# A change to a kernel

A Trainium2 kernel in raw Bass. Each change is traced through the code before it is run; then its result is given, and at the end why.

## The inputs

From the reference program:

~~~python
kernel_name = 'mk_decoder_preln_d2_seqx_r8_99a5a8'
~~~

The reference program's inputs, by name, type and shape:

~~~text
x: float32 [4, 256, 256]
ctx_2048: float32 [4, 256, 256]
itok_BxS_13_99985: int32 [4, 256]
L0_attn_Wqkv: float32 [256, 768]
L0_attn_Wo: float32 [256, 256]
L0_ffn_Wg: float32 [16, 256]
L0_ffn_W1: float32 [16, 176, 256]
L0_ffn_W3: float32 [16, 176, 256]
L0_ffn_W2: float32 [16, 256, 176]
L0_ffn_Ws1: float32 [352, 256]
L0_ffn_Ws3: float32 [352, 256]
L0_ffn_Ws2: float32 [256, 352]
L1_attn_w_qkv: float32 [768, 256]
L1_attn_w_proj: float32 [256, 256]
L1_ffn_w_gate: float32 [1024, 256]
L1_ffn_w_up: float32 [1024, 256]
L1_ffn_w_down: float32 [256, 1024]
L1_ffn_ln_weight: float32 [1024]
~~~

## The kernel

This version passes the check below. Parts that the changes do not touch are left out, as marked.

~~~python
from contextlib import ExitStack
import numpy as np
import concourse.bass as bass
from concourse import mybir
ALU = mybir.AluOpType
ACT = mybir.ActivationFunctionType
AX = mybir.AxisListType
F32 = mybir.dt.float32
F16 = mybir.dt.float16
BF16 = mybir.dt.bfloat16
I32 = mybir.dt.int32
U32 = mybir.dt.uint32
RADD = bass.bass_isa.ReduceOp.add
RMAX = bass.bass_isa.ReduceOp.max
P = 128
B, S, D = 4, 256, 256
T = B * S
KT = D // P
JT = S // P
H, HD = 16, 16
# ... lines 21 to 34 left out
ROUND = 12582912.0
# ... lines 36 to 40 left out
ITS = 2 * B
# ... lines 42 to 81 left out
def turn_bank(it):
    return 0 if it == ITS - 1 else 7
# ... lines 84 to 122 left out
        self.sem, self.per = sem, per
    def at(self, turn, k):
        return turn * self.per + k
def decoder(nc, x, tok, w0, wg, ctxT, w1, w3, w2, tern, lnw, const, ident16, sel0, out):
    ctx = ExitStack()
    with ctx:
        cursor = [-(-nc.sbuf_base // 32) * 32]
        def sb(name, shape, dt, at=None):
            size = int(np.prod(shape[1:])) * {F32: 4, F16: 2, BF16: 2, I32: 4}[dt]
            if at is None:
                at = cursor[0]
                cursor[0] += -(-size // 32) * 32
            t = nc.alloc_sbuf_tensor_at(name, shape, dt, offset=at)
            assert at + size <= nc.sbuf_usable_end, (name, at + size)
            return t
        def sig(name, per=1):
            return Signal(ctx.enter_context(nc.semaphore(name)), per)
        xs = sb("xs", [P, 2 * B, D], F32)
# ... lines 141 to 146 left out
        half = sb("half", [P, 11], F32)
# ... lines 148 to 169 left out
        sels = sb("sels", [P, MOE_PAD], F16)
        yah = sb("yah", [P, 3, KT, S], F16)
        yal = sb("yal", [P, 3, KT, S], F16)
        qTs, kTs = zip(*[(sb(f"qT{n}", [P, H // 2, S], F16), sb(f"kT{n}", [P, H // 2, S], F16)) for n in range(2)])
        pk0 = sb("pk0", [P, 2, 2, 512], F32)
        pk1e = sb("pk1e", [P, 2, 512], F32)
        qst = sb("qst", [P, JT, H, 64], F16)
        kst = sb("kst", [P, JT, H, 64], F16)
        vts = [sb(f"vt{n}", [P, JT, H, 32], F32) for n in range(2)]
        st = sb("st", [P, 2, JT, 6], F32)
# ... lines 180 to 185 stand in the diff
        yTl = sb("yTl", [P, KT, S], F16)
        ra_at = cursor[0]
        rA = sb("rA", [P, 512], F32)
        rB = sb("rB", [P, 512], F32)
        rr_at = cursor[0]
        rr = sb("rr", [P, JT, 512], F32)
        pk1o = sb("pk1o", [P, 2, 512], F32)
        pk1 = (pk1e, pk1o)
        nmx = sb("nmx", [P, JT, H], F32)
        mtok = sb("mtok", [P, JT, 2, 64], BF16)
# ... lines 196 to 243 left out
        cs, cq, ce, cm = [sb(name, [P, B, KT, D], F32, at=w_at + n * 2 * W_COLS + free_at)
                          for n, name in enumerate(("cs", "cq", "ce", "cm"))]
# ... lines 246 to 263 left out
        ps = ctx.enter_context(nc.psum_tensor("ps", [P, 8, 512], F32))
# ... lines 265 to 286 left out
        k_const = sig("k_const")
        w0_hi = sig("w0_hi")
        w0_lo = sig("w0_lo")
        c_amax = sig("c_amax")
        c_all = sig("c_all")
        c_done = sig("c_done")
        c_hi = sig("c_hi")
        c_lo = sig("c_lo")
        t_ok = sig("t_ok")
        stats = sig("stats")
        moments = sig("moments")
# ... lines 298 to 303 stand in the diff
        fT = sig("fT")
        f_hi = sig("f_hi")
        f_lo = sig("f_lo")
        qkv_ok = sig("qkv_ok", 2)
        rope_ok = sig("rope_ok", 2)
        qk_hi = sig("qk_hi", 2)
        v_ok = sig("v_ok", 2)
        qk_st = sig("qk_st", 2)
        st_T = sig("st_T", 4)
        st_a = sig("st_a", 2)
        st_d = sig("st_d", 2)
# ... lines 315 to 329 left out
        q_ok = sig("q_ok")
# ... lines 331 to 371 left out
        fr_T = sig("fr_T")
        fr_ev = sig("fr_ev")
        block = ctx.enter_context(nc.Block())
        x_v = x.rearrange("b (j p) d -> p b j d", p=P)
        out_v = out.rearrange("b (j p) d -> p b j d", p=P)
        xb = xs[:, :, :].rearrange("p (b j) d -> p b j d", b=B)
        order = [("head", 0), ("head", 1)]
        for it in range(ITS):
            order += [("router", it - 1)] * (1 <= it <= B)
            order += [("ffn", 0), ("ffn", 1)] * (it == ITS - 1)
# ... lines 382 to 387 stand in the diff
            order += [("output", it) if it < B else ("tail", it - B)]
        f_turn = {key: n for n, key in enumerate(order)}
        order = []
        for it in range(ITS):
            order += [("head", it + 1)] * (B <= it + 1 < ITS) + [("context", it) if it < B else ("output", it - B)]
        q_turn = {key: n for n, key in enumerate(order)}
        order = []
        for it in range(ITS - 1):
            order += [("head", it + 1)] * (it + 1 >= B) + [("output", it - B)] * (it >= B)
        order += [("ffn", 0), ("ffn", 1), ("output", B - 1), ("ffn", 2), ("ffn", 3)]
        r_turn = {key: n for n, key in enumerate(order)}
# ... lines 399 to 421 left out
            sp.dma_start(cd[:, :, :, :], ctxT).then_inc(d_cd.sem, 16)
            sp.dma_start(lnwb[:, :], lnw[None, :].to_broadcast([P, INNER])).then_inc(d_lnw.sem, 16)
            with sp.Fori(0, B) as b:
                sp.wait_ge(f_add.sem, 2 * b + 2)
                sp.dma_start(out_v[:, bass.ds(b, 1)], xb[:, bass.ds(b, 1)]).then_inc(d_out.sem, 16)
            sp.wait_ge(d_out.sem, 16 * B)
        @block.gpsimd
        def _(g):
            def rsqrt_ln(kind, b):
                ln = ln_turn[kind, b]
# ... lines 432 to 438 stand in the diff
                g.wait_ge(wst_hi.sem, q + 1)
                _, high, low = slice_of(q)
                for a in range(0, W_SLICE, LOW_PIECE):
                    cols = slice(a, a + LOW_PIECE)
                    last = g.tensor_tensor(low[:, cols], stage[:, q % STAGES, cols], high[:, cols], ALU.subtract)
                last.then_inc(wst_lo.sem, 1)
            def limited(it, n):
                for par in range(2):
                    g.wait_ge(p_ok.sem, p_ok.at(it, 2 * n + par + 1))
                    part = pk1[n // 3][:, par, :].rearrange("p (h q) -> p h q", q=P) if n % 3 == 0 else \
# ... lines 449 to 456 left out
            def ternary(n):
# ... lines 458 to 460 left out
                if n == 0:
                    g.tensor_scalar(wms[:, 0:1], wsc[:, 0:1], 1.0 / (QKV * D), 1e-5, ALU.mult, ALU.max)
                    stepped(g.tensor_scalar(wms[:, 1:2], aall[:, 2:3], 1.0 / (D * D), 1e-5, ALU.mult, ALU.max))
                else:
                    stepped(g.tensor_scalar(wms[:, n + 1:n + 2], wsc[:, 0:1], 1.0 / (INNER * D), 1e-5, ALU.mult, ALU.max))
                ks = slice(0, 2) if n == 0 else slice(n + 1, n + 2)
                g.tensor_tensor(winv[:, ks], wms[:, ks], half[:, 2:2 + ks.stop - ks.start], ALU.pow).then_inc(t_scale.sem, 1)
# ... lines 468 to 470 left out
                for a, z, k in parts:
                    last = g.tensor_scalar(w[:, a:z], w[:, a:z], winv[:, k:k + 1], ROUND, ALU.mult, ALU.add)
# ... lines 473 to 477 left out
                g.tensor_scalar(wt0[:, :] if n == 0 else wt[:, n - 1, :], w, -ROUND, 1.0, ALU.add, ALU.mult).then_inc(tern_q.sem, 1)
            def products(t, c):
# ... lines 480 to 485 left out
                g.tensor_tensor(fw[:, j, c * 512:(c + 1) * 512], fh[:, j, c * 512:(c + 1) * 512],
                                lnwb[:, c * 512:(c + 1) * 512], ALU.mult).then_inc(f_w.sem, 1)
            def inverse_root(t):
                j = t % 2
                g.wait_ge(f_sq.sem, t + 1)
                stepped(g.tensor_tensor(sse[:, j:j + 1], ssq[:, j:j + 1], half[:, 10:11], ALU.add))
                g.tensor_tensor(rms[:, j:j + 1], sse[:, j:j + 1], half[:, 0:1], ALU.pow).then_inc(f_p.sem, 1)
# ... lines 493 to 502 left out
            def cleared():
                g.memset(half[:, 0:2], -0.5)
                g.memset(half[:, 2:8], -1.0)
                g.memset(half[:, 8:10], LN_EPS)
                g.memset(half[:, 10:11], RMS_EPS)
# ... lines 508 to 526 left out
            rsqrt_ln("head", 0)
            context_maximum()
            context_split()
            rsqrt_ln("head", 1)
            for q in range(6):
                split_lo(q)
            rsqrt_ln("context", 0)
            rsqrt_ln("head", 2)
            split_lo(6)
            rsqrt_ln("router", 0)
# ... lines 537 to 540 left out
            rsqrt_ln("context", 1)
            rsqrt_ln("head", 3)
            rsqrt_ln("router", 1)
# ... lines 544 to 552 left out
            rsqrt_ln("context", 2)
            limited(3, 0)
            rsqrt_ln("head", 4)
            rsqrt_ln("router", 2)
# ... lines 557 to 563 left out
            rsqrt_ln("context", 3)
            limited(4, 0)
            rsqrt_ln("head", 5)
            rsqrt_ln("router", 3)
# ... lines 568 to 575 left out
            rsqrt_ln("tail", 0)
            limited(5, 0)
            rsqrt_ln("head", 6)
# ... lines 579 to 586 left out
            rsqrt_ln("tail", 1)
            limited(6, 0)
            rsqrt_ln("head", 7)
# ... lines 590 to 597 left out
            rsqrt_ln("tail", 2)
# ... lines 599 to 602 left out
            rsqrt_ln("tail", 3)
# ... lines 604 to 628 left out
        def _(pe):
            def turn32(src, ready, value, bank=7):
                pe.wait_ge(ready, value)
                for kt in range(KT):
                    for j in range(JT):
                        mm = pe.transpose(ps[:, bank, kt * S + j * P:kt * S + (j + 1) * P],
                                          src[:, j, kt * P:(kt + 1) * P], ident)
                mm.then_inc(fT.sem, 1)
            def awake(bank, count):
                for _ in range(count):
                    pe.matmul(ps[:, bank, :], idb[:, :], selh[:, 0:4, :], start=True, stop=True, skip_group_check=True)
            def awake_first(bank, count):
                pe.wait_ge(k_pool.sem, 1)
                for _ in range(count):
                    pe.matmul(ps[:, bank, 0:2 * P], ctk[:, 0, :], ctk[:, :, :], start=True, stop=True, skip_group_check=True)
            def turn16(src, ready, value, bank=7):
                pe.wait_ge(ready.sem, value)
                for kt in range(KT):
                    for j in range(JT):
                        mm = pe.transpose(bank16(bank)[:, kt * S + j * P:kt * S + (j + 1) * P],
                                          src[:, j, kt * P:(kt + 1) * P], id16[:, :])
                mm.then_inc(q_T.sem, 1)
            def three(out_ap, lh, ll, rh, rl):
                terms = [(lh, rh), (lh, rl), (ll, rh)]
                for n, (a, c) in enumerate(terms):
# ... lines 654 to 677 left out
            def scores_max(it, n):
# ... lines 679 to 692 left out
                elif n >= 3:
                    pe.wait_ge(mx_ok.sem, mx_ok.at(it, 2 * (n - 3) + 2))
                elif n < 2 and it:
                    pe.wait_ge(p_ok.sem, p_ok.at(it - 1, 10 + 2 * n))
                elif n == 2 and it:
# ... lines 698 to 701 left out
                for par in range(2):
                    bank = ps[:, first + par, :].rearrange("p (h k) -> p h k", k=width)
                    pe.matmul(bank[:, :, width - P:width], idb[:, :], mask_qk[:, 0:len(tiles), :],
                              start=True, stop=False, skip_group_check=True)
                for i, h in enumerate(tiles):
# ... lines 707 to 726 left out
            def scores_exp(it, n):
# ... lines 728 to 733 left out
                elif it == ITS - 1 and n == 1:
                    pe.wait_ge(f_lo.sem, f_turn["tail", B - 2] + 1)
# ... lines 736 to 738 left out
                for par in range(2):
                    if is_limited(it):
                        break
                    bank = ps[:, first + par, :].rearrange("p (h q) -> p h q", q=width)
                    pe.matmul(bank[:, :, 0:P], idb[:, :], mask_kq[:, 0:len(tiles), :],
                              start=True, stop=False, skip_group_check=True)
                for i, h in enumerate(tiles):
                    for part in range(2):
                        for par in range(2):
                            r = 64 * par
                            dst = ps[:, first + par, i * width:(i + 1) * width]
                            if part == 0:
                                pe.matmul(dst, selh[r:r + 48, h + par, :], mT[r:r + 48, q0:S],
                                          start=(is_limited(it) and i == 0), stop=False, skip_group_check=True)
                            else:
                                mm = pe.matmul(dst, kT[r:r + 48, h // 2, kt * P:(kt + 1) * P],
# ... lines 755 to 780 left out
            def back(it, h):
# ... lines 782 to 784 left out
                elif not is_mixed(it) and it:
                    pe.wait_ge(lg_d.sem, it)
                for grp in range(2):
                    for j in range(JT):
                        mm = pe.transpose(ps[:, back_bank(it), grp * S + j * P:grp * S + (j + 1) * P],
                                          oTs[:, grp, j * P:(j + 1) * P], ident)
                mm.then_inc(oo_ps.sem, 1)
            def first_turn(it):
                if it == ITS:
                    return
                if 1 < it <= B + 1:
                    pe.wait_ge(x_ok.sem, 2 * (it - 1))
                elif it > B + 1:
                    pe.wait_ge(f_lo.sem, f_turn["tail", it - B - 2] + 1)
# ... lines 799 to 805 stand in the diff
                    turn16(qh, hq_ok, it - B + 1)
            def project(it, j):
                if it == ITS:
                    return
                if j == 0:
                    pe.wait_ge(f_lo.sem if it < B else q_ev.sem, (f_turn if it < B else q_turn)["head", it] + 1)
                    if it == 0:
                        pe.wait_ge(w0_lo.sem, 1)
                    if it == B:
                        pe.wait_ge(tern_q.sem, 1)
                else:
# ... lines 817 to 820 left out
                for bank, a, z in ((6, 0, 512), (7, 512, QKV)):
                    if it < B:
                        mm = three(ps[:, bank, 0:z - a], lh, ll, lambda kt: W(w0h, kt, a, z), lambda kt: W(w0l, kt, a, z))
                    else:
                        for kt in range(KT):
                            mm = pe.matmul(ps[:, bank, 0:z - a], lh(kt), wt0[:, kt * QKV + a:kt * QKV + z],
                                           start=(kt == 0), stop=(kt == 1))
                mm.then_inc(qkv_ok.sem, 1)
            def router_turned(it):
                pe.wait_ge(ctk_ok.sem, it)
                if not is_mixed(it):
                    pe.wait_ge(mx_ok.sem, mx_ok.at(it + 1, 12))
                for j in range(JT):
# ... lines 834 to 840 stand in the diff
                for j in range(JT):
                    rows = slice(j * P, (j + 1) * P)
                    mm = three(ps[:, back_bank(b + 1), j * E0:(j + 1) * E0],
                               lambda kt: yah[:, s, kt, rows], lambda kt: yal[:, s, kt, rows],
                               lambda kt: WG(w0h, kt), lambda kt: WG(w0l, kt))
                mm.then_inc(lg_ok.sem, 1)
            def gate(n):
                kind, b, p = pair_of(n)
                turn = n - ALL_MOE
                if n == 0:
# ... lines 851 to 855 left out
                elif turn < 2:
                    pe.wait_ge(e_hc.sem, ALL_MOE)
                elif turn == 2:
# ... lines 859 to 863 left out
                if p == 0:
                    pe.wait_ge(f_lo.sem, f_turn["router" if kind == "moe" else "tail", b] + 1)
# ... lines 866 to 872 left out
            def first_product(n, which, bank, ready):
                kind, b, p = pair_of(n)
                s = slot_of(kind, b)
                for par in range(tiles_of(n)):
                    for m, (a, c) in enumerate(((0, 0), (0, 1), (1, 0))):
                        for kt in range(KT):
                            w = (wh, wl)[a][which][:, kt * MOE_PAD + (2 * p + par) * P:kt * MOE_PAD + (2 * p + par + 1) * P] \
                                if kind == "moe" else (ch, cl)[a][:, p, kt, par * P:(par + 1) * P]
                            mm = pe.matmul(ps[:, bank, par * S:(par + 1) * S], w, (yah, yal)[c][:, s, kt, :],
# ... lines 882 to 893 left out
            def down(n):
                kind, b, p = pair_of(n)
                last = tiles_of(n) - 1
                if kind == "moe":
# ... lines 898 to 900 left out
                    bank, first, final = 1, p == 0, n + 1 == pairs_upto(kind, b)
                    terms = [(hh[:, n % 2], w2h), (hh[:, n % 2], w2l), (hl[:, n % 2], w2h)]
                else:
# ... lines 904 to 906 left out
                    bank, first, final = gate_bank(n), True, True
                    terms = [(hs[:, n % 3], None)]
                for par in range(last + 1):
                    for j in range(JT):
                        for m, (inner, w) in enumerate(terms):
                            w = cd[:, p, par, :] if w is None else w[:, (2 * p + par) * D:(2 * p + par + 1) * D]
                            mm = pe.matmul(ps[:, bank, j * D:(j + 1) * D],
# ... lines 914 to 933 left out
            def gate_up(t, c):
# ... lines 935 to 944 left out
                elif t == FFN_WIDE:
# ... lines 946 to 954 left out
            def rounded_turned(b):
                bank = rounded_bank(b)
# ... lines 957 to 960 left out
                for kt in range(KT):
                    for j in range(JT):
                        mm = pe.transpose(bank16(bank)[:, kt * S + j * P:kt * S + (j + 1) * P],
# ... lines 964 to 977 left out
            def ffn_down(t):
                if t:
                    pe.wait_ge(f_add.sem, t)
                if t == 2:
                    pe.wait_ge(f_lo.sem, f_turn["tail", B - 1] + 1)
# ... lines 983 to 987 left out
            def output_turned(it):
                turn32(o, o_ok.sem, o_ok.at(it, 2))
            def first_output(it):
                pe.wait_ge(f_lo.sem, f_turn["output", it] + 1)
# ... lines 992 to 997 left out
            def context_turned(it):
                turn16(qq, q_ok, it + 1)
            def context_products(it):
                if it == 0:
                    pe.wait_ge(c_done.sem, 1)
                pe.wait_ge(q_ev.sem, q_turn["context", it] + 1)
                for j in range(JT):
                    for kt in range(KT):
                        mm = pe.matmul(ps[:, 6 + j, kt * D:(kt + 1) * D], yTh[:, kt, j * P:(j + 1) * P],
                                       c8[:, it, kt, :], start=True, stop=True)
                mm.then_inc(xa_ok.sem, 1)
            def rounded_output_turned(it):
                turn16(qq, q_ok, it + 1, turn_bank(it))
            def ternary_output(it):
                pe.wait_ge(q_ev.sem, q_turn["output", it - B] + 1)
                for j in range(JT):
                    for kt in range(KT):
                        mm = pe.matmul(ps[:, out_bank(it), j * D:(j + 1) * D], yTh[:, kt, j * P:(j + 1) * P],
# ... lines 1016 to 1022 stand in the diff
                down_left(it - 1)
                gates(it, 0)
                if it == 1:
                    awake(1, 5)
                if it + 1 < B:
                    first_turn(it + 1)
                ups(it, 0)
                scores_exp(it, 1)
                outs(it, 0)
                if it + 1 < B:
# ... lines 1033 to 1249 left out
        def _(act):
            first_cols = KT * QKV
            def first_weights_high(part):
                cols = (slice(0, first_cols), slice(first_cols, 2080))[part]
                act.wait_ge((d_wqkv, d_w0)[part].sem, (16, 32)[part])
                act.activation(w0h[:, cols], w0s[:, cols], ACT.Copy).then_inc(w0_hi.sem, 1)
            def masks_made():
                act.wait_ge(d_c.sem, 16)
                act.activation(idb[:, :], ident, ACT.Copy)
                act.activation(mask_qk[:, :, :], cst[:, None, C_QK:C_QK + P].to_broadcast([P, 4, P]), ACT.Copy)
                act.activation(mask_kq[:, :, :], cst[:, None, C_KQ:C_KQ + P].to_broadcast([P, 4, P]), ACT.Copy)
                act.activation(selh[:, :, :], cst[:, C_SELH:C_SELH + H, None].to_broadcast([P, H, P]),
                               ACT.Copy).then_inc(k_const.sem, 1)
# ... lines 1263 to 1268 stand in the diff
            def output_high(it):
                split_hi("output", it, yTh[:, :, :])
            def rounded_rows(kind, b):
                src, dst, ready = {"head": (y, qh, hq_ok), "output": (o, qq, q_ok), "ffn": (y, qh, fr_ok)}[kind]
                act.wait_ge(r_sc.sem, r_turn[kind, b] + 1)
                if r_turn[kind, b]:
                    older, n = next(key for key in r_turn if r_turn[key] == r_turn[kind, b] - 1)
                    act.wait_ge({"head": hq_ok, "output": q_ok, "ffn": fr_ok}[older].sem,
                                {"head": n - B + 1, "output": n + B + 1, "ffn": n + 1}[older])
                for j in range(JT):
                    last = act.activation(qf[:, j, :], src[:, j, :], ACT.Copy, scale=sc[:, j:j + 1], bias=ROUND)
                last.then_inc(r_q.sem, 1)
                act.wait_ge(r_q.sem, r_turn[kind, b] + 1)
                act.activation(dst[:, :, :], qf[:, :, :], ACT.Copy, bias=-ROUND).then_inc(ready.sem, 1)
            def quantised(kind, b, bank=7):
                act.wait_ge(q_T.sem, q_turn[kind, b] + 1)
                act.activation(yTh[:, :, :], bank16(bank)[:, 0:KT * S].rearrange("p (k t) -> p k t", k=KT),
                               ACT.Copy).then_inc(q_ev.sem, 1)
            def experts_hi(kind, b, bank):
                older = last_read_of(kind, b)
                if older is not None and older[0] == "moe":
                    act.wait_ge(e_b.sem, pairs_upto(*older))
                elif older is not None:
                    act.wait_ge(e_a.sem, pairs_upto(*older))
                split_hi("router" if kind == "moe" else "tail", b, yah[:, slot_of(kind, b), :, :], bank)
            def stacks(it, j):
# ... lines 1295 to 1301 left out
                act.activation(vts[it % 2][:, j, :, 0:HD], ps[:, 7, 0:D].rearrange("p (h c) -> p h c", h=H), ACT.Copy,
                               scale=1.0 if it < B else scalh[:, it % 2, j:j + 1]).then_inc(v_ok.sem, 1)
# ... lines 1304 to 1330 left out
            def exponentials(it, n):
# ... lines 1332 to 1334 left out
                for par in range(2):
                    dst = pk1[n // 3][:, par, :] if n % 3 == 0 else pk0[:, n % 3 - 1, par, :]
                    act.activation(dst, ps[:, exp_bank(it, n) + par, :], ACT.Exp,
                                   scale=float(HD) ** -0.5).then_inc(p_ok.sem, 1)
            def first_turn(it):
                if it < B:
                    split_hi("head", it, yTh[:, :, :])
                elif it < ITS:
                    quantised("head", it)
# ... lines 1344 to 1355 left out
            def magnitudes(n):
                act.wait_ge(d_ts.sem, 16 * (n + 1))
                cuts = (0, 768, 1536, 2048) if n == 0 else (0, 1024, 2048)
                for i, (a, z) in enumerate(zip(cuts, cuts[1:])):
# ... lines 1360 to 1388 left out
            def silu(t, c):
# ... lines 1390 to 1392 left out
                act.activation(fs[:, j, c * 512:(c + 1) * 512], ps[:, ffn_banks(t, c)[0], :], ACT.Silu,
                               scale=gg[:, b % 2, 0, j:j + 1]).then_inc(f_sil.sem, 1)
            def squares(t):
                j = t % 2
                act.wait_ge(f_h.sem, f_h.at(t, 2))
                act.activation(fsq[:, j, :], fh[:, j, :], ACT.Square, scale=float(INNER) ** -0.5,
                               accum_out=ssq[:, j:j + 1]).then_inc(f_sq.sem, 1)
            def rounded(t):
# ... lines 1401 to 1404 left out
                for c in range(2):
                    act.activation(ff[:, j, c * 512:(c + 1) * 512], fw[:, j, c * 512:(c + 1) * 512], ACT.Copy,
                                   scale=gd[:, j:j + 1], bias=ROUND).then_inc(f_q.sem, 1)
            def down(t):
                for c in range(2):
                    act.wait_ge(f_qT.sem, f_qT.at(t, c + 1))
                    act.activation(fqT[:, t % 2, 4 * c:4 * c + 4, :],
                                   ps[:, FFN_TURN + c, :].rearrange("p (c t) -> p c t", c=4),
                                   ACT.Copy, bias=-ROUND).then_inc(f_ev.sem, 1)
            def phase_a(it):
                routes = 1 <= it <= B
                high_left(it - 1)
                exponentials(it, 0)
                sil(it, 0)
                if it + 1 < B:
                    first_turn(it + 1)
                exponentials(it, 1)
                if it + 1 >= B:
# ... lines 1423 to 1428 stand in the diff
                if it == 2:
                    magnitudes(0)
                if it < 2:
                    slices(9 * it)
                sil(it, 2)
                if routes:
                    router_exp(it - 1)
                exponentials(it, 3)
                turned(it, 0)
                stacks(it + 1, 0)
# ... lines 1439 to 1463 left out
            def phase_b0(it):
                sil(it, 7)
                output_high(it)
                if it == 0:
                    slices(6)
                sil(it, 8)
                quantised("context", it)
                if it == 0:
                    slices(7)
                    slices(8)
                sil(it, 9)
                if it:
                    router_turned(it - 1)
# ... lines 1477 to 1482 stand in the diff
                sil(it, 12)
            def phase_b1(it):
                b = it - B
                sil(it, 7)
                rounded_rows("output", b)
                quantised("output", b, turn_bank(it))
                sil(it, 8)
                sil(it, 9)
                if b == 0:
                    router_turned(it - 1)
                if it + 1 < ITS:
# ... lines 1494 to 1505 stand in the diff
            context_high()
            stacks(0, 0)
            stacks(0, 1)
            for u in range(2):
                turned_queries(0, u)
# ... lines 1511 to 1516 stand in the diff
            for it in range(B, ITS - 1):
                phase_a(it)
                phase_b1(it)
            last = ITS - 1
            rounded_rows("ffn", 0)
            exponentials(last, 0)
            exponentials(last, 1)
            exponentials(last, 2)
            sil(last, 0)
            exponentials(last, 3)
# ... lines 1527 to 1529 left out
            rounded_turned(0)
            turned(last, 1)
            silu(0, 0)
            rounded_rows("ffn", 1)
            rounded_turned(1)
            sil(last, 1)
            sil(last, 2)
            rounded_rows("output", B - 1)
            quantised("output", B - 1, turn_bank(last))
            sil(last, 3)
            silu(0, 1)
# ... lines 1541 to 1546 stand in the diff
            sil(ITS, 1)
            silu(2, 1)
            rounded(0)
            squares(1)
            squares(2)
            silu(3, 0)
            down(0)
            silu(3, 1)
            sil(ITS, 2)
            sil(ITS, 3)
            rounded(1)
# ... lines 1558 to 1588 left out
        def _(dve):
# ... lines 1590 to 1599 left out
            def to_e4m3_part(out16, src, e, m, part):
                if part == 0:
                    return TS(e.bitcast(U32), src.bitcast(U32), 0x7F800000, None, ALU.bitwise_and)
                if part == 1:
                    return TS(m, e, FP8_LEAST, FP8_ROUND, ALU.max, ALU.mult)
# ... lines 1605 to 1607 left out
            def moments_of(kind, b):
                ln = ln_turn[kind, b]
                if ln < 2:
                    dve.wait_ge((d_x, d_rest)[ln].sem, 16)
                for j in range(JT):
                    last = dve.bn_stats(st[:, ln % 2, j, :], tile_of(b % B, j))
                last.then_inc(stats.sem, 1)
                dve.wait_ge(stats.sem, ln + 1)
                for j in range(JT):
                    last = dve.bn_aggr(mv[:, ln % 2, j, :], st[:, ln % 2, j, :])
                last.then_inc(moments.sem, 1)
            def normalised(kind, b, dst=y, own=True):
                ln = ln_turn[kind, b]
                dve.wait_ge(rstd_ok.sem, ln + 1)
                if dst is y:
                    older = ("head", B) if (kind, b) == ("context", B - 1) else \
                        ("head", b - 1) if kind == "head" and b > B else \
                        (("head", ITS - 1) if b == 0 else ("ffn", b - 1)) if kind == "ffn" else None
                    if older:
                        dve.wait_ge(r_q.sem, r_turn[older] + 1)
                for j in range(JT):
                    last = TS(dst[:, j, :], tile_of(b % B, j), mv[:, ln % 2, j, 0:1], rstd[:, ln % 2, j:j + 1],
# ... lines 1630 to 1636 stand in the diff
                dve.wait_ge(d_c.sem, 16)
                dve.tensor_copy(gm[:, :, 4:12], cst[:, None, C_PAD:C_PAD + 8].to_broadcast([P, JT, 8]))
                dve.tensor_copy(mk[:, :, 16:20], cst[:, None, C_PAD:C_PAD + 4].to_broadcast([P, JT, 4]))
            def token_experts():
                dve.wait_ge(d_sel.sem, 32)
                dve.memset(tge[:, :, 0:1], 1.0)
                dve.memset(tge[:, :, E1:E1 + 1], 0.0)
                link(dve.tensor_copy(tkf[:, :], tki[:, :]))
                for e in range(1, E1):
                    last = TS(tge[:, :, e], tkf[:, :], float(e * (VOCAB // E1)), None, ALU.is_ge)
# ... lines 1647 to 1652 left out
            xj = lambda b: xs[:, 2 * b:2 * b + 2, :]
# ... lines 1654 to 1659 left out
            def context_scaled():
                dve.wait_ge(c_all.sem, 1)
                link(TS(cam[:, :], cam2[:, :], 1e-6, None, ALU.max))
                TS(csw[:, :, :, :].rearrange("p e k n -> p (e k n)"), cam[:, :], 1.0 / FP8_MAX, None, ALU.mult)
                link(dve.reciprocal(cri[:, :], cam[:, :]))
                link(TS(cam2[:, :], cri[:, :], FP8_MAX, None, ALU.mult))
                link(TT(blocks(cq), blocks(cs), cam2[:, :, None].to_broadcast([P, 16, P]), ALU.mult))
# ... lines 1667 to 1672 left out
            def split_lo(kind, b, dst, high, bank=7):
                dve.wait_ge(f_hi.sem, f_turn[kind, b] + 1)
                TT(dst, ps[:, bank, :].rearrange("p (k t) -> p k t", k=KT), high, ALU.subtract).then_inc(f_lo.sem, 1)
            def experts_lo(kind, b, bank):
                s = slot_of(kind, b)
                split_lo("router" if kind == "moe" else "tail", b, yal[:, s, :, :], yah[:, s, :, :], bank)
            def int8(kind, b, src, scales):
# ... lines 1680 to 1684 left out
                TS(sd[:, 0:2], sf[:, 0:2], 1.0 / 127.0, None, ALU.mult)
                link(dve.reciprocal(ri[:, 0:2], sf[:, 0:2]))
                for worth, w in scales:
                    TS(worth, sd[:, 0:2], wms[:, w:w + 1], None, ALU.mult)
                TS(sc[:, 0:2], ri[:, 0:2], 127.0, None, ALU.mult).then_inc(r_sc.sem, 1)
# ... lines 1690 to 1714 left out
            def normal(it, h):
                if it > B:
                    dve.wait_ge(r_q.sem, r_turn["output", it - 1 - B] + 1)
                dve.wait_ge(oo_ps.sem, oo_ps.at(it, h + 1))
                heads = ps[:, back_bank(it), :].rearrange("p (g j h c) -> p g j h c", g=2, j=JT, h=4)
                for j in range(JT):
                    last = dve.reciprocal(rc[:, j, :, :], heads[:, :, j, :, HD])
                link(last)
                for j in range(JT):
                    last = TT(o[:, j, P * h:P * h + P].rearrange("p (g h c) -> p g h c", g=2, h=4), heads[:, :, j, :, 0:HD],
# ... lines 1725 to 1731 stand in the diff
                    if it == B:
                        dve.wait_ge(t_scale.sem, 1)
                    int8("head", it, y, [(scalh[:, it % 2, :], 0)])
            def first_low(it):
                if it < B:
                    split_lo("head", it, yTl[:, :, :], yTh[:, :, :])
            def queries_keys(it, j):
                if it == ITS:
                    return
                dve.wait_ge(qkv_ok.sem, qkv_ok.at(it, j + 1))
                if it < B:
                    qk = ps[:, 6, :].rearrange("p (h c) -> p h c", c=HD)
                    cosb = cst[:, None, C_COS + HD * j:C_COS + HD * (j + 1)].to_broadcast([P, 2 * H, HD])
                    TT(rA[:, :].rearrange("p (h c) -> p h c", c=HD), qk, cosb, ALU.mult)
                    pairs = lambda t: t.rearrange("p (h c two) -> p h c two", c=HD // 2, two=2)
                    for s_ in range(2):
                        sinb = cst[:, C_SIN + HD * j:C_SIN + HD * (j + 1)].rearrange("p (c two) -> p c two", two=2)[:, None, :, s_]
                        last = TT(pairs(rB[:, :])[:, :, :, s_], pairs(ps[:, 6, :])[:, :, :, 1 - s_],
                                  sinb.to_broadcast([P, 2 * H, HD // 2]), ALU.mult)
                    link(last)
                    TT(rr[:, j, :], rA[:, :], rB[:, :], ALU.add).then_inc(rope_ok.sem, 1)
                else:
                    TS(rr[:, j, :], ps[:, 6, :], scalh[:, it % 2, j:j + 1], None, ALU.mult).then_inc(rope_ok.sem, 1)
# ... lines 1755 to 1760 left out
            def router_groups(b):
# ... lines 1762 to 1764 left out
                link(TT(prob[:, :, :], lex[:, :, :], lrc[:, :, None].to_broadcast([P, JT, E0]), ALU.mult))
# ... lines 1766 to 1775 left out
            def router_experts(b):
                for j in range(JT):
                    last = TT(cw[:, j, :].rearrange("p (g e) -> p g e", g=4), prob[:, j, :].rearrange("p (g e) -> p g e", g=4),
                              gs[:, j, :, None].to_broadcast([P, 4, 4]), ALU.mult)
# ... lines 1780 to 1794 left out
            def times_up(n):
# ... lines 1796 to 1799 left out
                TT(hs[:, n % 3, 0:w], hs[:, n % 3, 0:w], ps[:, up_bank(n), 0:w], ALU.mult).then_inc(e_hb.sem, 1)
            def times_share(n):
# ... lines 1802 to 1804 left out
                TT(hs[:, n % 3, 0:w], hs[:, n % 3, 0:w], ps[:, gate_bank(n), 0:w], ALU.mult).then_inc(e_hc.sem, 1)
# ... lines 1806 to 1809 left out
            def own_added(n):
# ... lines 1811 to 1817 left out
                for j in range(JT):
                    last = dve.scalar_tensor_tensor(tile_of(b, j), ps[:, gate_bank(n), j * D:(j + 1) * D],
                                                    toh[:, 2 * b + j, p:p + 1], tile_of(b, j), ALU.mult, ALU.add)
# ... lines 1821 to 1839 left out
            def mixture_ended(it):
                if is_mixture(it):
                    inner_low(MIXED[it][0] + MOE_PAIRS - 1)
                    experts_added(it - 2)
                    if it < ITS - 2:
                        moments_of("head", it + 2)
            def rounded_norm(b):
                normalised("ffn", b)
# ... lines 1848 to 1852 left out
            def inner(t, c):
# ... lines 1854 to 1858 left out
                dve.scalar_tensor_tensor(fh[:, j, cols], ps[:, ffn_banks(t, c)[1], :], gg[:, b % 2, 1, j:j + 1],
                                         fs[:, j, cols], ALU.mult, ALU.mult).then_inc(f_h.sem, 1)
# ... lines 1861 to 1864 left out
            def rounded(t):
# ... lines 1866 to 1868 left out
                link(TS(gb[:, one], ga[:, one], rms[:, one], 1e-5, ALU.mult, ALU.max))
                TS(gf[:, one], gb[:, one], wms[:, 4:5], 1.0 / 127.0, ALU.mult, ALU.mult)
# ... lines 1871 to 1873 left out
                TS(gd[:, one], gc[:, one], 127.0, rms[:, one], ALU.mult, ALU.mult).then_inc(f_g.sem, 1)
            def added(t):
                b, j = divmod(t, 2)
                dve.wait_ge(f_dn.sem, t + 1)
                dve.scalar_tensor_tensor(tile_of(b, j), ps[:, ffn_out_bank(t), 0:D], gf[:, j:j + 1], tile_of(b, j),
                                         ALU.mult, ALU.add).then_inc(f_add.sem, 1)
            def phase_a(it):
                routes = 1 <= it <= B
                if it == 0:
                    first_weights_low(1)
                mixture_ended(it - 1)
                if routes:
                    moments_of("router", it - 1)
                hb(it, 0)
                if it + 1 < B:
                    first_low(it + 1)
# ... lines 1890 to 1896 stand in the diff
                if it == 0:
                    context_scaled()
                own(it, 0)
                hb(it, 1)
                if routes:
                    experts_lo("moe", it - 1, 0)
                hc(it, 1)
                if routes:
                    router_scores(it - 1)
                if it + 1 >= B:
# ... lines 1907 to 1949 left out
            def phase_b0(it):
# ... lines 1951 to 1956 left out
                moments_of("context", b)
# ... lines 1958 to 1961 left out
                normalised("context", b)
# ... lines 1963 to 1965 left out
                if b < B - 2:
                    moments_of("head", b + 2)
# ... lines 1968 to 1984 left out
            def phase_b1(it):
                b = it - B
                output_rounded(it)
                hb(it, 7)
                maximum(it + 1, 2)
                hc(it, 7)
                own(it, 7)
                maximum(it + 1, 3)
                ternary_added(it)
                hb(it, 8)
# ... lines 1995 to 2001 stand in the diff
                hb(it, 9)
                maximum(it + 1, 5)
                hc(it, 9)
                own(it, 9)
                maxima_low(it + 1)
                hb(it, 10)
                hc(it, 10)
                experts_lo("hash", b, turn_bank(it))
                own(it, 10)
                ending(it)
            def output_low(it):
                split_lo("output", it, yTl[:, :, :], yTh[:, :, :])
            def output_added(b):
                dve.wait_ge(att_ok.sem, b + 1)
# ... lines 2016 to 2022 stand in the diff
                link(TS(sf[:, 0:4], am[:, 0:4], 1e-4, None, ALU.max))
                TS(sd[:, 0:4], sf[:, 0:4], 1.0 / FP8_MAX, None, ALU.mult)
                link(dve.reciprocal(ri[:, 0:4], sf[:, 0:4]))
                link(TS(sc[:, 0:4], ri[:, 0:4], FP8_MAX, None, ALU.mult))
                link(TT(four(cf), four(y), sc[:, 0:4, None].to_broadcast([P, 4, P]), ALU.mult))
                to_e4m3(qq[:, :, :].rearrange("p j d -> p (j d)"), cf[:, :, :].rearrange("p j d -> p (j d)"),
                        rA[:, :], rB[:, :]).then_inc(q_ok.sem, 1)
            def context_factors(b):
                for j in range(JT):
                    last = TT(cmb[:, j, :, :], sd[:, 2 * j:2 * j + 2, None].to_broadcast([P, KT, 2]), csw[:, b, :, :], ALU.mult)
                link(last)
            def context_added(b):
                dve.wait_ge(xa_ok.sem, b + 1)
                scaled = rr[:, :, :].rearrange("p j (k n c) -> p (j k n) c", k=KT, n=2)
                link(TT(scaled, ps[:, 6:8, :].rearrange("p j (k n c) -> p (j k n) c", k=KT, n=2),
                        cmb[:, :, :, :].rearrange("p j k n -> p (j k n)")[:, :, None].to_broadcast([P, 8, P]), ALU.mult))
                link(TT(xj(b), xj(b), rr[:, :, 0:D], ALU.add))
                TT(xj(b), xj(b), rr[:, :, D:2 * D], ALU.add).then_inc(x_ok.sem, 1)
                dve.wait_ge(x_ok.sem, 2 * b + 2)
            def output_rounded(it):
                dve.wait_ge(o_ok.sem, o_ok.at(it, 2))
                int8("output", it - B, o, [(scal[:, :], 1)])
            def ternary_added(it):
                b = it - B
                dve.wait_ge(att_ok.sem, it + 1)
                for j in range(JT):
                    last = dve.scalar_tensor_tensor(tile_of(b, j), ps[:, out_bank(it), j * D:(j + 1) * D], scal[:, j:j + 1],
                                                    tile_of(b, j), ALU.mult, ALU.add)
                last.then_inc(xt_ok.sem, 1)
# ... lines 2052 to 2058 stand in the diff
            token_experts()
            context_amax()
            queries_keys(0, 1)
            for j in range(JT):
                low_parts(0, j)
            maximum(0, 0)
            moments_of("head", 1)
            for n in range(1, 6):
                maximum(0, n)
            maxima_low(0)
            first_norm(1)
# ... lines 2070 to 2079 left out
            rounded_norm(1)
            own(last, 1)
            normal(last, 1)
            output_rounded(last)
            inner(0, 0)
            hb(last, 1)
            hb(last, 2)
            hb(last, 3)
            inner(0, 1)
            ternary_added(last)
# ... lines 2090 to 2096 stand in the diff
            largest(0)
            rounded(0)
            inner(2, 0)
            own(last, 4)
            hb(ITS, 0)
            moments_of("ffn", 2)
            inner(2, 1)
            hb(ITS, 1)
            own(ITS, 1)
            largest(1)
# ... lines 2107 to 2180 left out
~~~

## The check

Each version is built for the chip and then run in the instruction-level simulator with its race detector on. The run must end, and the outputs must be finite and agree with the reference within bounds. A version can fail by a data race, a semaphore race, a deadlock, NaN or inf, wrong values, a read of memory that it has not written, or a refusal by the build. The simulator fills memory that was never written with NaN and refuses most reads of bytes that still belong to an earlier tile.

## Change 1, to the kernel above

~~~diff
--- before.py
+++ after.py
@@ -180,6 +180,8 @@
         mv = sb("mv", [P, 2, JT, 2], F32)
         ve = sb("ve", [P, 2, JT], F32)
         rstd = sb("rstd", [P, 2, JT], F32)
+        nsh = sb("nsh", [P, 2, JT], F32)
+        nmr = sb("nmr", [P, 2, JT], F32)
         y = sb("y", [P, JT, D], F32)
         yr = sb("yr", [P, JT, D], F32)
         yTh = sb("yTh", [P, KT, S], F16)
@@ -298,6 +300,8 @@
         veps = sig("veps")
         rstd_ok = sig("rstd_ok")
         y_ok = sig("y_ok")
+        ya_ok = sig("ya_ok")
+        shift_ok = sig("shift_ok")
         x_ok = sig("x_ok")
         xm_ok = sig("xm_ok")
         xt_ok = sig("xt_ok")
@@ -382,6 +386,10 @@
             order += [("context", it) if it < B else ("tail", it - B)] + [("head", it + 2)] * (it + 2 < ITS)
         order += [("ffn", 2), ("ffn", 3)]
         ln_turn = {key: n for n, key in enumerate(order)}
+        def by_scalar(kind, b):
+            return kind in ("router", "tail") or kind == "head" and b < B
+        ya_turn = {key: n for n, key in enumerate([key for key in order if by_scalar(*key)])}
+        y_turn = {key: n for n, key in enumerate([key for key in order if not by_scalar(*key)])}
         order = [("head", 0)]
         for it in range(ITS):
             order += [("head", it + 1)] * (it + 1 < B) + [("router", it - 1)] * (1 <= it <= B)
@@ -432,7 +440,15 @@
                 g.wait_ge(moments.sem, ln + 1)
                 g.tensor_tensor(ve[:, ln % 2, :], mv[:, ln % 2, :, 1], half[:, 8:10], ALU.add).then_inc(veps.sem, 1)
                 g.wait_ge(veps.sem, ln + 1)
+                older = [key for key in ln_turn if ln_turn[key] == ln - 2 and by_scalar(*key)]
+                if older:
+                    g.wait_ge(ya_ok.sem, ya_turn[older[0]] + 1)
+                if by_scalar(kind, b):
+                    g.tensor_tensor(nsh[:, ln % 2, :], mv[:, ln % 2, :, 0], half[:, 2:4], ALU.mult)
                 g.tensor_tensor(rstd[:, ln % 2, :], ve[:, ln % 2, :], half[:, 0:2], ALU.pow).then_inc(rstd_ok.sem, 1)
+                if by_scalar(kind, b):
+                    g.wait_ge(rstd_ok.sem, ln + 1)
+                    g.tensor_tensor(nmr[:, ln % 2, :], nsh[:, ln % 2, :], rstd[:, ln % 2, :], ALU.mult).then_inc(shift_ok.sem, 1)
             def split_lo(q):
                 if q == 6:
                     g.wait_ge(m_ok.sem, 2)
@@ -799,7 +815,7 @@
                 if it < B:
                     if it == 0:
                         pe.wait_ge(d_c.sem, 16)
-                    turn32(y, y_ok.sem, ln_turn["head", it] + 1)
+                    turn32(y, ya_ok.sem, ya_turn["head", it] + 1)
                 else:
                     if it > B + 1:
                         awake(7, 10)
@@ -834,7 +850,7 @@
                     mm = pe.transpose(bank16(0)[:, j * P:(j + 1) * P], ctk[:, j, :], id16[:, :])
                 mm.then_inc(cw_T.sem, 1)
             def router_norm_turned(b):
-                turn32(yr, y_ok.sem, ln_turn["router", b] + 1, bank=0)
+                turn32(yr, ya_ok.sem, ya_turn["router", b] + 1, bank=0)
             def logits(b):
                 pe.wait_ge(f_lo.sem, f_turn["router", b] + 1)
                 s = slot_of("moe", b)
@@ -1016,7 +1032,7 @@
                                        wt0[:, 1536 + kt * D:1536 + (kt + 1) * D], start=(kt == 0), stop=(kt == 1))
                 mm.then_inc(att_ok.sem, 1)
             def tail_turned(it):
-                turn32(yr, y_ok.sem, ln_turn["tail", it - B] + 1, turn_bank(it))
+                turn32(yr, ya_ok.sem, ya_turn["tail", it - B] + 1, turn_bank(it))
             def phase_a(it):
                 routes = 1 <= it <= B
                 scores_exp(it, 0)
@@ -1263,6 +1279,20 @@
             def context_high():
                 act.wait_ge(d_ctx.sem, 16)
                 act.activation(ch[:, :, :, :], cs[:, :, :, :], ACT.Copy).then_inc(c_hi.sem, 1)
+            def normed(kind, b):
+                ln = ln_turn[kind, b]
+                dst = y if kind == "head" else yr
+                act.wait_ge(shift_ok.sem, ya_turn[kind, b] + 1)
+                if kind == "head" and b == 1:
+                    act.wait_ge(fT.sem, f_turn["head", 0] + 1)
+                elif kind == "head" and b:
+                    act.wait_ge(q_ok.sem, b - 1)
+                elif kind != "head" and (kind, b) != ("router", 0):
+                    act.wait_ge(fT.sem, f_turn[(kind, b - 1) if b else ("router", B - 1)] + 1)
+                for j in range(JT):
+                    last = act.activation(dst[:, j, :], xs[:, 2 * (b % B) + j, :], ACT.Identity,
+                                          scale=rstd[:, ln % 2, j:j + 1], bias=nmr[:, ln % 2, j:j + 1])
+                last.then_inc(ya_ok.sem, 1)
             def split_hi(kind, b, dst, bank=7):
                 act.wait_ge(fT.sem, f_turn[kind, b] + 1)
                 act.activation(dst, ps[:, bank, :].rearrange("p (k t) -> p k t", k=KT), ACT.Copy).then_inc(f_hi.sem, 1)
@@ -1423,6 +1453,7 @@
                     rounded_rows("head", it + 1)
                     first_turn(it + 1)
                 if routes:
+                    normed("router", it - 1)
                     experts_hi("moe", it - 1, 0)
                 sil(it, 1)
                 exponentials(it, 2)
@@ -1477,6 +1508,8 @@
                 maxima_high(it + 1)
                 sil(it, 10)
                 maxima_turned(it + 1)
+                if it < 2:
+                    normed("head", it + 2)
                 if it == 3:
                     magnitudes(1)
                 sil(it, 11)
@@ -1494,12 +1527,14 @@
                     maxima_high(it + 1)
                     maxima_turned(it + 1)
                 sil(it, 10)
+                normed("tail", b)
                 experts_hi("hash", b, turn_bank(it))
                 if b < 2:
                     magnitudes(b + 2)
                 sil(it, 11)
                 sil(it, 12)
             first_weights_high(0)
+            normed("head", 0)
             first_turn(0)
             masks_made()
             first_weights_high(1)
@@ -1511,6 +1546,7 @@
                 turned_keys(0, u)
             maxima_high(0)
             maxima_turned(0)
+            normed("head", 1)
             for it in range(B):
                 phase_a(it)
                 phase_b0(it)
@@ -1541,6 +1577,7 @@
             squares(0)
             silu(1, 0)
             silu(1, 1)
+            normed("tail", B - 1)
             experts_hi("hash", B - 1, turn_bank(last))
             silu(2, 0)
             sil(ITS, 0)
@@ -1630,7 +1667,7 @@
                               ALU.subtract, ALU.mult)
                 last.then_inc(y_ok.sem, 1)
                 if own:
-                    dve.wait_ge(y_ok.sem, ln + 1)
+                    dve.wait_ge(y_ok.sem, y_turn[kind, b] + 1)
             def tile_of(b, j):
                 return xs[:, 2 * b + j, :]
             def constants_made():
@@ -1725,7 +1762,7 @@
                               rc[:, j, :, :, None].to_broadcast([P, 2, 4, HD]), ALU.mult)
                 last.then_inc(o_ok.sem, 1)
             def first_norm(it):
-                if it == ITS:
+                if it < B or it == ITS:
                     return
                 normalised("head", it, y, it >= B)
                 if it >= B:
@@ -1890,7 +1927,7 @@
                 elif it + 1 < ITS:
                     first_norm(it + 1)
                 if routes:
-                    normalised("router", it - 1, yr, False)
+                    pass
                 hc(it, 0)
                 if it + 1 < B:
                     queries_keys(it + 1, 0)
@@ -1995,7 +2032,6 @@
                 moments_of("tail", b)
                 maximum(it + 1, 4)
                 hc(it, 8)
-                normalised("tail", b, yr, False)
                 own(it, 8)
                 if b == 0:
                     router_experts(it - 1)
@@ -2016,7 +2052,7 @@
                 TT(xj(b), xj(b), ps[:, 6, :].rearrange("p (j d) -> p j d", j=JT), ALU.add).then_inc(x_ok.sem, 1)
                 dve.wait_ge(x_ok.sem, 2 * b + 1)
             def context_quantised(b):
-                dve.wait_ge(y_ok.sem, ln_turn["context", b] + 1)
+                dve.wait_ge(y_ok.sem, y_turn["context", b] + 1)
                 if b == B - 1:
                     dve.wait_ge(hq_ok.sem, 1)
                 link(dve.tensor_reduce(am[:, 0:4], four(y), AX.X, ALU.max, apply_absolute_value=True))
@@ -2052,7 +2088,6 @@
                 dve.wait_ge(xt_ok.sem, b + 1)
             moments_of("head", 0)
             constants_made()
-            normalised("head", 0, y, False)
             first_weights_low(0)
             first_low(0)
             queries_keys(0, 0)
@@ -2090,7 +2125,6 @@
             moments_of("tail", B - 1)
             inner(1, 0)
             own(last, 2)
-            normalised("tail", B - 1, yr, False)
             inner(1, 1)
             own(last, 3)
             experts_lo("hash", B - 1, turn_bank(last))
~~~

### Trace

1. The hunks in order.
- SBUF: `nsh` and `nmr`, [P, 2, 2] F32, 16 bytes each, padded to 32.
- Semaphores: `ya_ok`, `shift_ok`.
- Tables: `by_scalar`, `ya_turn`, `y_turn` next to `ln_turn`.
- Pool `rsqrt_ln`: a wait on `ya_ok`, an `nsh` product, an `nmr` product.
- PE: three `turn32` calls wait on `ya_ok`.
- ACT: `normed`, called for head 0-3, router 0-3, tail 0-3.
- DVE: `normalised` is dropped for those twelve keys; the remaining `y_ok` waits use `y_turn`.

2. Turns, with B=4 and ITS=8. `ln_turn`: head0 0, head1 1, context0 2, head2 3, router0 4, context1 5, head3 6, router1 7, context2 8, head4 9, router2 10, context3 11, head5 12, router3 13, tail0 14, head6 15, tail1 16, head7 17, tail2 18, ffn0 19, ffn1 20, tail3 21, ffn2 22, ffn3 23. `ya_turn`: head0 0, head1 1, head2 2, router0 3, head3 4, router1 5, router2 6, router3 7, tail0-3 8-11. `y_turn`: context0-2 0-2, head4 3, context3 4, head5-7 5-7, ffn0-3 8-11.

3. Does each engine follow those counts? ACT issues head0, head1, head2 (`phase_b0(0)`), router0 (`phase_a(1)`), head3 (`phase_b0(1)`), router1, router2, router3, tail0, tail1, tail2, tail3: equal to `ya_turn`. Pool issues in `ln_turn` order, so `shift_ok` counts the same keys. DVE makes context0-2, then head4 by `first_norm(4)` in `phase_a(3)`, then context3: equal to `y_turn`. `context_quantised(3)` waits for 5, the fifth increment. Counts agree.

4. Pool chain. `nsh` multiplies the mean by `half[:, 2:4]`, set by `g.memset(half[:, 2:8], -1.0)`, so it holds minus the mean. `nmr` reads `nsh` and `rstd` after `g.wait_ge(rstd_ok.sem, ln + 1)`. Is `nsh`, which has no increment, finished? It precedes the `rstd` instruction, and the Trainium skill's GPSIMD Engine Reference has core k serve partitions 16k..16k+15 of each instruction and begin N+1 when its share of N is done. The warning there concerns partitions written by a different core; here both operands lie on the same partitions. The completed `rstd` therefore covers `nsh`. ACT waits on `shift_ok`, which covers `rstd` too.

5. Reuse of `rstd` and `nmr`, slot `ln % 2`. Turn 3 waits for head1's `ya_ok` 2; turn 5 for head2's 3; turn 6 for router0's 4; turn 15 for router3's 8; turn 23 for tail3's 12. Turn 4 follows context0 at turn 2, whose own call already waited for head0. For DVE readers, such as context0 at turn 2, router0's `moments` increment comes from DVE after `normalised("context", 0)`. Closed.

6. Reuse of `mv`: a new hazard, since DVE used to wait for `rstd_ok` on every key. Can `bn_aggr` of turn L+2 overwrite the mean that Pool still reads for `nsh` of L?
- L=0: before `moments_of("context", 0)`, DVE runs `first_low(0)`, which waits `f_hi`, after `fT`, after `ya_ok` 1.
- L=1: `normalised("context", 0)` waits `rstd_ok` 3 before the head2 moments.
- L=3, 6: `first_low(2)` and `first_low(3)` come in `phase_a(1)` and `phase_a(2)`, before the next context moments.
- L=4, 7, 10: `normalised("context", 1..3)` waits for turns 5, 8, 11 before the moments of turns 6, 9, 12.
- L=13: `experts_lo("moe", 3, 0)` waits `f_hi` before head6's moments in `mixture_ended`.
- L=14, 16, 18, 21: `experts_lo("hash", b, ...)` precedes the moments of turns 16, 18, 20, 23.
Each is ordered, since `nsh` is issued before the `rstd` of that turn.

7. Writes of `y` by ACT. head1 waits `fT` 1, so PE has read head0. head2 waits `q_ok` 1 and head3 waits `q_ok` 2; `context_quantised` increments `q_ok` by the final `to_e4m3(...)`, after `four(y)` was read. In the other direction, `normalised("context", 0)` writes `y` after `first_low(1)`, which follows PE's read of head1; context1 and context2 follow `first_low(2)` and `first_low(3)`. From head4 on the writer is DVE alone, with its `r_q` waits kept.

8. Writes of `yr`. router0 is first; router b waits `fT` of router b-1; tail0 waits that of router 3; tail b that of tail b-1. PE's last transpose carries the increment. Closed.

9. `xs` is now read by ACT. Its data were ready before the moments: `d_x`/`d_rest`, then DVE's `x_ok` wait in `context_added` and the `xt_ok` wait in `ternary_added`. The next write of the same batch is `output_added` (behind `att_ok`), `experts_added`, `own_added`, or after tail b the hash products; each depends on PE products of the transposed norm, so on `ya_ok`. The concurrent `own(it, 8)` in `phase_b1` serves an earlier hash batch. The bodies of `own` and `experts_added` are partly left out, but the printed data flow gives the order.

10. Deadlock? Pool's wait at turn 5 needs ACT's head2 norm in `phase_b0(0)`. That norm needs `shift_ok` 3, from Pool's `rsqrt_ln("head", 2)`, which follows context0 and needs only head1's `ya_ok`. Head1's norm stands at the end of the ACT prologue and needs Pool after `context_split`, which `context_high()` feeds earlier on ACT. On DVE the head1 moments follow `maximum(0, 0)`, whose input needs no ACT `phase_a`. The head2 moments stand shortly after `normalised("context", b)`, and ACT's wait for them comes after `quantised("context", it)` and `maxima_turned`. The lines between on DVE are left out; nothing printed ties them to `sil(it, 11)`. For routers and tails, `normed` stands directly before `experts_hi`, which already needed the same turn. Tail3: Pool's turn 21 looks at ffn0, so adds no wait. No cycle.

11. Legality and values. `ACT.Identity` with [P, 1] fp32 `scale` and `bias` pointers is the affine form of ScalarE, and identity is in every table set. It yields x·rstd − mean·rstd, against (x−mean)·rstd before: fp32 rounding differences only. The int8 heads and the context quantisation keep the DVE form. A router choice near a tie might move, which is a small risk. The two tiles add 64 bytes; the total cannot be formed.

12. Other edges lost: the removed `normalised` calls held only the `rstd_ok` wait for `own=False` keys; step 6 covers the buffers printed for it. A `y_ok` wait on an old count in a left-out line would hang, but every `y_ok` wait printed is converted.

13. Forecast: no fault found. The riskiest new access is Pool's read of `mv` for `nsh` against DVE's `bn_aggr` two turns later, closed by `dve.wait_ge(f_hi.sem, f_turn[kind, b] + 1)` and by the context norms' `rstd_ok` wait. The version should pass.

Verdict before the run: it passes the check (chance of passing: 86 in 100).

### Result

The version passed the check.

## Why change 1 passed

A near version failed with a data race:

~~~text
RaceCondition: Single-core race (core 0)
READ(nsh_95) without proper synchronization with prior op WRITE(nsh_95) which is Pool instruction #21, but this READ is only synchronized with Pool instructions through #20.
Prior Instruction I-264 :  PL TensorTensor out=[dt.float32@nsh_95_set:[[4, 128], [1, 2]]] in=[dt.float32@mv_92_set:[[8, 128], [2, 2]], dt.float32@half_56_set+2:[[11, 128], [1, 2]]] op=AluOpType.mult 
Current Instruction I-266 :  PL TensorTensor wait:S[rstd_ok]>=1 out=[dt.float32@nmr_96_set:[[4, 128], [1, 2]]] in=[dt.float32@nsh_95_set:[[4, 128], [1, 2]], dt.float32@rstd_94_set:[[4, 128], [1, 2]]] op=AluOpType.mult  update:S[shift_ok]++1
~~~

From that version to this one:

~~~diff
--- before.py
+++ after.py
@@ -444,7 +444,8 @@
                 if older:
                     g.wait_ge(ya_ok.sem, ya_turn[older[0]] + 1)
+                if by_scalar(kind, b):
+                    g.tensor_tensor(nsh[:, ln % 2, :], mv[:, ln % 2, :, 0], half[:, 2:4], ALU.mult)
                 g.tensor_tensor(rstd[:, ln % 2, :], ve[:, ln % 2, :], half[:, 0:2], ALU.pow).then_inc(rstd_ok.sem, 1)
                 if by_scalar(kind, b):
-                    g.tensor_tensor(nsh[:, ln % 2, :], mv[:, ln % 2, :, 0], half[:, 2:4], ALU.mult)
                     g.wait_ge(rstd_ok.sem, ln + 1)
                     g.tensor_tensor(nmr[:, ln % 2, :], nsh[:, ln % 2, :], rstd[:, ln % 2, :], ALU.mult).then_inc(shift_ok.sem, 1)
@@ -1541,5 +1542,4 @@
             stacks(0, 0)
             stacks(0, 1)
-            normed("head", 1)
             for u in range(2):
                 turned_queries(0, u)
@@ -1547,4 +1547,5 @@
             maxima_high(0)
             maxima_turned(0)
+            normed("head", 1)
             for it in range(B):
                 phase_a(it)
~~~

The place most likely to break is the hand-over of `nsh` inside `rsqrt_ln`, where Pool writes a tile and reads it back. The `nsh` product has no increment of its own. Here it is issued before the `pow` that ends in `.then_inc(rstd_ok.sem, 1)`, and the `nmr` product follows `g.wait_ge(rstd_ok.sem, ln + 1)`. The awaited instruction is therefore later on Pool than the `nsh` write, and that wait covers both operands.

The near version issued `nsh` after the `pow`. The message counts the write I-264 as Pool instruction #21 and finds the read I-266, with `wait:S[rstd_ok]>=1`, synchronised only "through #20". Instruction #20 is likely the `pow`, since it carries the awaited increment.

The deciding rule comes from the message: a wait on a Pool compute instruction's increment covers Pool compute instructions up to that one, and a later write needs its own completion. The GPSIMD page warns of a different Q7 core's partitions. Both products use 128 partitions with no partition offset shown, so each core reads its own share. The page does not show that the near version would read stale bytes on a chip (not run).

Against reuse, `g.wait_ge(ya_ok.sem, ya_turn[older[0]] + 1)` holds Pool until ACT has read the slot's older `rstd` and `nmr`.

The trace in hindsight. The forecast was right. Step 4 decided it: "The completed `rstd` therefore covers `nsh`" names the pair and order that the near version lacks, though it leans on the per-core share where the message counts instructions up to the awaited one.

Step 10 is false where it says the head2 call "needs only head1's `ya_ok`". `rsqrt_ln("head", 2)` also waits for `moments` 4 and `veps` 4; the step itself takes up the moments afterwards.

The turn tables and the listed `ya_ok` values recount correctly. Steps 6, 9 and 10 rest partly on left-out lines: `is_mixture`, the batch that `own(it, 8)` serves, and the DVE lines in between. The pass settles for the simulator their race and deadlock doubts, and the step 11 routing-tie doubt on the tested inputs.

To carry over. When a Pool helper gains a product whose result a later Pool instruction reads, with only a wait on a Pool compute instruction's increment between them, check that the awaited increment belongs to that product or to a Pool compute instruction issued after it, not to one issued before.
